# A change to a kernel

A Trainium2 kernel in raw Bass. Each change is traced through the code before it is run; then its result is given, and at the end why.

## The inputs

From the reference program:

~~~python
kernel_name = 'mk_early_fusion_d2_tok_img768_r4_1cc73a'
~~~

The reference program's inputs, by name, type and shape:

~~~text
x: float32 [16, 3, 84, 84]
txt: float32 [16, 128, 192]
L0_tok_W: float32 [192, 3, 16, 16]
L0_tok_b: float32 [192]
L0_tok_alpha_w: float32 []
L0_tok_alpha_a: float32 []
L0_attn_W: float32 [4, 192, 192]
L0_attn_b: float32 [4, 192]
L0_attn_bn_gamma: float32 [4, 192]
L0_attn_bn_beta: float32 [4, 192]
L0_attn_bn_mean: float32 [4, 192]
L0_attn_bn_var: float32 [4, 192]
L0_ffn_phi: float32 [192, 32, 32]
L0_ffn_scale: float32 [1]
L0_ffn_w1: float32 [32, 192, 768]
L0_ffn_b1: float32 [32, 768]
L0_ffn_w2: float32 [32, 768, 192]
L0_ffn_b2: float32 [32, 192]
L1_attn_ln_w: float32 [192]
L1_attn_w_comp: float32 [192, 128]
L1_attn_w_qkv: float32 [128, 576]
L1_attn_w_reso: float32 [128, 48]
L1_attn_qn_w: float32 [16]
L1_attn_kn_w: float32 [16]
L1_attn_w_outgate: float32 [128, 192]
L1_attn_head_decay: float32 [12]
L1_attn_temperature: float32 [1]
L1_attn_w_proj: float32 [192, 192]
L1_attn_memn_w: float32 [192]
L1_attn_ffn_ln_w: float32 [192]
L1_attn_w1: float32 [192, 512]
L1_attn_w2: float32 [192, 512]
L1_attn_w3: float32 [512, 192]
L1_ffn_w_router: float32 [8, 192]
L1_ffn_expert_bias: float32 [8]
L1_ffn_Wg: float32 [8, 384, 192]
L1_ffn_Wu: float32 [8, 384, 192]
L1_ffn_Wd: float32 [8, 192, 384]
L1_ffn_sg: float32 [384, 192]
L1_ffn_su: float32 [384, 192]
L1_ffn_sd: float32 [192, 384]
~~~

## The kernel

This version passes the check below. Parts that the changes do not touch are left out, as marked.

~~~python
import concourse.bass as bass
from concourse import mybir
from contextlib import ExitStack
FP32 = mybir.dt.float32
F32R = mybir.dt.float32r
BF16 = mybir.dt.bfloat16
U32 = mybir.dt.uint32
I32 = mybir.dt.int32
ALU = mybir.AluOpType
ACT = mybir.ActivationFunctionType
AXX = mybir.AxisListType.X
B = 16
D = 192
DC = 96
NPATCH = 25
NTXT = 128
N = NPATCH + NTXT
# ... lines 18 to 21 left out
E0, S0, H0 = 32, 32, 768
SLOTS = E0 * S0
NG = SLOTS // 128
HEADS, DH = 12, 16
E1, F1 = 8, 384
ROUND = 1.5 * 2.0 ** 23
TM = 102
# ... lines 29 to 36 left out
TILE_AT = (NPATCH, 0)
TILE_ROWS = (NTXT, NPATCH)
D_AT = (0, 128)
D_ROWS = (128, D - 128)
# ... lines 41 to 50 left out
        self.before = self.n
# ... lines 52 to 67 left out
def patches(nc, t, psum):
    KC = KPATCH // 128
    with ExitStack() as ctx:
        def sb(name, shape, dt=FP32):
            return ctx.enter_context(nc.sbuf_tensor("tok_" + name, shape, dt))
# ... lines 73 to 90 left out
        def _(sp):
# ... lines 92 to 100 left out
            sp.dma_start(t["h_dram"][:, NPATCH:N, :], t["txt"]).then_inc(s["txt_copied"], 16)
            for q in range(4):
                sp.wait_ge(s["scaled"], q + 1)
                for k in range(4):
                    sp.dma_start(t["h_dram"][4 * q + k, 0:NPATCH, :],
                                 emb[NPATCH * k:NPATCH * k + NPATCH, q, :]).then_inc(s["stored"], 16)
            sp.wait_ge(s["stored"], 16 * 16)
            sp.wait_ge(s["txt_copied"], 16)
        @block.vector
        def _(dve):
# ... lines 111 to 114 left out
            def quantise(src, dst, ra, out_sem):
                ch.link(nc.vector.tensor_scalar(src, src, ra, -128.0, ALU.mult, ALU.max))
                ch.link(nc.vector.tensor_scalar(src, src, 127.0, ROUND, ALU.min, ALU.add))
                nc.vector.tensor_scalar(dst, src, -ROUND, None, ALU.add).then_inc(out_sem, 1)
# ... lines 119 to 128 left out
        def _(pe):
# ... lines 130 to 139 left out
            for k in range(KC):
                pe.wait_ge(s["evacuated"], KC + k - 1)
                for px in range(5):
                    src = imgq[:, px, 8 * k:8 * k + 8, :].rearrange("p r j -> p (r j)")
# ... lines 144 to 153 left out
        def _(act):
            for k in range(KC):
                act.wait_ge(s["turned"], k + 1)
                nc.scalar.copy(wT[:, k, :], turn_ps[k % 2][:, 0:D]).then_inc(s["evacuated"], 1)
# ... lines 158 to 161 left out
def spiking_attention(nc, t, psum):
    TURNS = B // 2
    with ExitStack() as ctx:
        def sb(name, shape, dt=FP32):
            return ctx.enter_context(nc.sbuf_tensor("spk_" + name, shape, dt))
# ... lines 167 to 172 left out
        ones = sb("ones", [DC, 128])
# ... lines 174 to 186 left out
        xs = sb("xs", [DC, 2, 2, N])
# ... lines 188 to 193 left out
        xn = sb("xn", [128, 4, D])
# ... lines 195 to 209 left out
        def _(sp):
# ... lines 211 to 215 left out
            def load(dst, sem, i, u):
# ... lines 217 to 220 left out
            def store_h1(i):
                sp.wait_ge(s["h1_ready"], i + 1)
                for b in range(2):
                    sp.dma_start(t["h1_dram"][2 * i + b, NPATCH:N, :], h1[:, 2 * b, :]).then_inc(s["h1_out"], 16)
                    sp.dma_start(t["h1_dram"][2 * i + b, 0:NPATCH, :], h1[0:NPATCH, 2 * b + 1, :]).then_inc(s["h1_out"], 16)
            def store_xn(i):
                sp.wait_ge(s["xn_ready"], i + 1)
                for b in range(2):
                    sp.dma_start(t["xn_dram"][2 * i + b, NPATCH:N, :], xn[:, 2 * b, :]).then_inc(s["xn_out"], 16)
                    sp.dma_start(t["xn_dram"][2 * i + b, 0:NPATCH, :], xn[0:NPATCH, 2 * b + 1, :]).then_inc(s["xn_out"], 16)
# ... lines 231 to 282 left out
        def _(dve):
            ch = Chain(dve, s["chain"], s["passed"])
            nc.vector.memset(ones[:, :], 1.0).then_inc(s["ones_ready"], 1)
# ... lines 286 to 294 left out
            nc.vector.tensor_tensor(thr_d[:, :, :], ident[0:DC, 0:DC].unsqueeze(1).to_broadcast([DC, 6, DC]),
                                    thr_c[:, 2:8].unsqueeze(2).to_broadcast([DC, 6, DC]), ALU.mult).then_inc(s["thr_ready"], 1)
            nc.vector.tensor_tensor(wrow[:, :, :], wrow[:, :, :],
                                    inv_c[:, :].unsqueeze(2).to_broadcast([DC, 8, D]), ALU.mult).then_inc(s["wrow_ready"], 1)
# ... lines 299 to 334 left out
            def make_xs(i):
                dve.wait_ge(s["xa_ps"], i + 1)
                dve.wait_ge(s["sp_ps"], i)
                for c in range(2):
                    st = nc.vector.tensor_scalar(xs[:, c, :, :], psum[0:DC, 5 + c, 0:2 * N].rearrange("p (b n) -> p b n", b=2),
# ... lines 340 to 348 left out
            def make_kv(i):
                dve.wait_ge(s["kv_ps"], i + 1)
                dve.wait_ge(s["kvh_ps"], i)
                nc.vector.tensor_tensor(kv[:, :, :], psum[:, 4:8, 0:2 * D],
                                        thr_r[:, 0:2 * D].unsqueeze(1).to_broadcast([128, 4, 2 * D]),
                                        ALU.is_ge).then_inc(s["kv_ready"], 1)
            def residual(i, u, k):
                dve.wait_ge(s["sp_ps"], i + 1)
                nc.vector.tensor_tensor(spike[:, :, :], psum[:, 0:2, 0:2 * D].rearrange("p k (a d) -> p k a d", a=2),
                                        thr_r[:, 2 * D:3 * D].unsqueeze(1).unsqueeze(1).to_broadcast([128, 2, 2, D]),
# ... lines 359 to 403 left out
        def _(act):
# ... lines 405 to 407 left out
            nc.scalar.copy(thr_r[:, :].rearrange("p (k n) -> p k n", k=2), psum[:, 4:6, 0:3 * DC]).then_inc(s["thr_out"], 1)
            for c in range(2):
                act.wait_ge(s["w_turned"], c + 1)
                nc.scalar.copy(wT[:, c, :].rearrange("p (k o) -> p k o", k=2),
                               psum[0:DC, 2 * c:2 * c + 2, 0:4 * DC]).then_inc(s["w_out"], 1)
            def copy_yT(i):
                act.wait_ge(s["yT_ps"], i + 1)
                act.wait_ge(s["kv_ps"], i)
                nc.scalar.copy(yT[:, :, :, :], psum[0:DC, 0:2, 0:2 * N].rearrange("p c (b n) -> p c b n", b=2)).then_inc(s["yT_ready"], 1)
            def copy_xnT(i):
                act.wait_ge(s["xnT_ps"], i + 1)
                act.wait_ge(s["xnT_out"], i * 32)
                nc.scalar.copy(xnT[:, :, :, :], psum[0:DC, 2:4, 0:2 * N].rearrange("p c (b n) -> p c b n", b=2)).then_inc(s["xnT_ready"], 1)
# ... lines 421 to 428 left out
        def _(pe):
            pe.wait_ge(s["ones_ready"], 1)
            pe.wait_ge(s["thr_ready"], 1)
            for k in range(2):
                mm = nc.tensor.matmul(psum[:, 4 + k, 0:3 * DC], ones[:, :], thr_d[:, 3 * k:3 * k + 3, :].rearrange("p a b -> p (a b)"),
# ... lines 434 to 443 left out
            def turned(src, bank):
                for c in range(2):
                    for b in range(2):
                        for tile in range(2):
                            rows, at = TILE_ROWS[tile], b * N + TILE_AT[tile]
                            mm = nc.tensor.transpose(psum[0:DC, bank + c, at:at + rows],
                                                     src[0:rows, 2 * b + tile, c * DC:c * DC + DC], ident[0:rows, 0:rows])
# ... lines 451 to 486 left out
            def project_kv(i, middle):
                pe.wait_ge(s["kv_ready"], i)
                for n, j in enumerate((3, 0, 1, 2)):
# ... lines 490 to 493 left out
                    at = TILE_AT[j % 2]
                    for c in range(2):
                        mm = nc.tensor.matmul(psum[:, 4 + j, 0:2 * D], yT[:, c, j // 2, at:at + 128],
                                              wT[:, c, D:3 * D], start=(c == 0), stop=(c == 1))
                mm.then_inc(s["kv_ps"], 1)
            def turn_xn(i, latest):
# ... lines 500 to 502 left out
                turned(xn, 2).then_inc(s["xnT_ps"], 1)
            def spikes(i, latest):
                pe.wait_ge(s["xs_ready"], i + 1)
                pe.wait_ge(s["yT_ready"], latest)
                for j in range(4):
                    at = TILE_AT[j % 2]
                    for c in range(2):
                        mm = nc.tensor.matmul(psum[:, j // 2, (j % 2) * D:(j % 2) * D + D], xs[:, c, j // 2, at:at + 128],
# ... lines 511 to 522 left out
                if middle:
                    spikes(i - 1, i + 1)
            turns(pe, turn)
            product_kv(TURNS - 1)
            attend(TURNS - 1)
            turn_xn(TURNS - 2, TURNS)
            pe.wait_ge(s["spike_ready"], TURNS - 1)
            spikes(TURNS - 1, TURNS)
            turn_xn(TURNS - 1, TURNS)
def dispatch(nc, t, psum, slotsT):
    HALF = 512
    GROUP = 4
    TILES = B + B // GROUP
    with ExitStack() as ctx:
# ... lines 537 to 553 stand in the diff
        se = sb("se", [128, E0])
        rse = sb("rse", [128, E0])
        sg = sb("sg", [128, E0])
        z = sb("z", [128, 1])
        kc = sb("kc", [128, 2, E0])
# ... lines 559 to 573 stand in the diff
        def _(sp):
            sp.dma_start(ident[:, :], t["ident"]).then_inc(s["consts_in"], 16)
            phi = t["ffn_phi"].rearrange("d e s -> d (e s)")
            sp.dma_start(phin[:, 0, :], phi[0:128, :]).then_inc(s["consts_in"], 16)
            for half in range(2):
                sp.dma_start(phin[64 * half:64 * half + 64, 1, :], phi[128:D, :]).then_inc(s["consts_in"], 16)
            sp.dma_start(scale[:, :], row_bc(t["ffn_scale"], 128)).then_inc(s["consts_in"], 16)
            def load_turned(T):
                u, b, q = T % 2, batch_of(T), T // (GROUP + 1)
                if b is None:
                    def dst(lo, hi, c):
                        return xnT[lo:hi, u, c, :].rearrange("p (r n) -> p r n", r=GROUP)[:, :, 0:NPATCH]
                    rows = t["xnT_dram"][GROUP * q:GROUP * q + GROUP, :, :, :].rearrange("b c p n -> (c p) b n")[:, :, 0:NPATCH]
                else:
                    def dst(lo, hi, c):
                        return xnT[lo:hi, u, c, :]
                    rows = t["xnT_dram"][b, :, :, :].rearrange("c p n -> (c p) n")[:, NPATCH:N]
                sp.dma_start(dst(0, 128, 0), rows[0:128]).then_inc(t_in[u], 16)
                for half in range(2):
                    sp.dma_start(dst(64 * half, 64 * half + 64, 1), rows[128:D]).then_inc(t_in[u], 16)
# ... lines 594 to 607 stand in the diff
                if b is None:
                    for r in range(GROUP):
                        sp.dma_start(t["cwT_dram"][GROUP * q + r, :, :, 0:NPATCH].rearrange("g p n -> p g n"),
                                     cwT[:, u, :, 32 * r:32 * r + NPATCH]).then_inc(stored[u], 16)
# ... lines 612 to 617 stand in the diff
            for T in range(TILES):
                if T + 2 < TILES:
# ... lines 620 to 625 stand in the diff
            for u in range(2):
                sp.wait_ge(stored[u], 16 * stores_upto(TILES - 2 + u))
        @block.vector
        def _(dve):
            ch = Chain(dve, s["chain"])
            nc.vector.memset(xnT[:, 0, :, :], 0.0).then_inc(s["cleared"], 1)
            nc.vector.memset(ones[:, :], 1.0).then_inc(s["ones_ready"], 1)
            dve.wait_ge(s["consts_in"], 80)
            nc.vector.tensor_tensor(sq, phin[:, :, :], phin[:, :, :], ALU.mult).then_inc(s["sq_ready"], 1)
            dve.wait_ge(s["norm_ps"], 1)
            nc.vector.tensor_scalar(nrm, psum[:, 0:2, :].rearrange("p a b -> p (a b)"), 1e-24, None, ALU.max).then_inc(s["norm2"], 1)
            dve.wait_ge(s["root"], 1)
            ch.link(nc.vector.reciprocal(nrm, nrm))
            ch.link(nc.vector.tensor_scalar(nrm, nrm, scale[:, :], None, ALU.mult))
            ch.link(nc.vector.tensor_tensor(phin[:, :, :], phin[:, :, :], nrm.unsqueeze(1).to_broadcast([128, 2, SLOTS]), ALU.mult))
            nc.vector.tensor_copy(phins[:, 0:3:2, :], phin[:, :, :]).then_inc(s["phin_hi"], 1)
            dve.wait_ge(s["phin_hi"], 1)
            nc.vector.tensor_tensor(phins[:, 1, :], phin[:, 0, :], phins[:, 0, :].bitcast(FP32), ALU.subtract).then_inc(s["phin_ready"], 1)
            nc.vector.tensor_tensor(phins[64:128, 2, :], phin[64:128, 1, :], phins[64:128, 2, :].bitcast(FP32),
                                    ALU.subtract).then_inc(s["phin_ready"], 1)
            def rest(T):
                u = T % 2
                dve.wait_ge(s["xn_hi"], T + 1)
# ... lines 649 to 655 stand in the diff
                ch.link(nc.vector.tensor_reduce(m[:, :], lg, AXX, ALU.max))
                if T >= 2:
                    dve.wait_ge(s["cwT_ps"], T - 1)
                nc.vector.tensor_tensor(ev, lg, m[:, :].unsqueeze(2).to_broadcast([128, E0, S0]), ALU.subtract).then_inc(s["shifted"], 1)
                ch.link(nc.vector.tensor_reduce(top[:, :], m[:, :], AXX, ALU.max))
                if T:
                    dve.wait_ge(s["gexped"], T)
                nc.vector.tensor_scalar(mg[:, :], m[:, :], top[:, :], None, ALU.subtract).then_inc(s["mg_ready"], 1)
                if T + 1 < TILES:
                    rest(T + 1)
                dve.wait_ge(s["exped"], T + 1)
                ch.link(nc.vector.tensor_reduce(se[:, :], ev, AXX, ALU.add))
                dve.wait_ge(s["gexped"], T + 1)
                nc.vector.reciprocal(rse[:, :], se[:, :])
                ch.link(nc.vector.tensor_tensor(sg[:, :], se[:, :], mg[:, :], ALU.mult))
# ... lines 671 to 693 stand in the diff
        def _(act):
            act.wait_ge(s["norm2"], 1)
            nc.scalar.activation(nrm, nrm, ACT.Sqrt).then_inc(s["root"], 1)
            def round_off(T):
                u = T % 2
                act.wait_ge(t_in[u], 48 * (T // 2) + 48)
                if T >= 2:
                    act.wait_ge(s["logits"], T - 1)
                nc.scalar.copy(xnTs[:, u, 0, :, :], xnT[:, u, :, :]).then_inc(s["xn_hi"], 1)
            def softmax(T):
                act.wait_ge(s["shifted"], T + 1)
# ... lines 705 to 710 stand in the diff
                if c:
                    nc.scalar.copy(slotsT[D_ROWS[c]:2 * D_ROWS[c], c, :, b, :], src)
                nc.scalar.copy(slotsT[0:D_ROWS[c], c, :, b, :], src).then_inc(s["slots_out"], 1)
            def copy_cwT(T):
                act.wait_ge(s["cwT_ps"], T + 1)
                if T >= 2:
                    act.wait_ge(stored[T % 2], 16 * stores_upto(T - 2))
                nc.scalar.copy(cwT[:, T % 2, :, :], psum[:, 2:4, :].rearrange("p k (g n) -> p (k g) n", n=128)).then_inc(s["cwT_out"], 1)
            round_off(0)
            for T in range(TILES + 1):
                if T + 1 < TILES:
                    round_off(T + 1)
                if T < TILES:
                    softmax(T)
                if T:
                    b = batch_of(T - 1)
# ... lines 727 to 732 stand in the diff
        def _(pe):
            pe.wait_ge(s["ones_ready"], 1)
            pe.wait_ge(s["sq_ready"], 1)
            for k in range(2):
                for c in range(2):
                    rows = D_ROWS[c]
                    mm = nc.tensor.matmul(psum[:, k, :], ones[0:rows, :], sq[0:rows, c, k * HALF:k * HALF + HALF],
                                          start=(c == 0), stop=(c == 1))
            mm.then_inc(s["norm_ps"], 1)
            pe.wait_ge(s["phin_ready"], 2)
            def logits(T):
                u = T % 2
                pe.wait_ge(s["xn_lo"], T + 1)
                if T:
                    pe.wait_ge(s["shifted"], T)
                for k in range(2):
                    parts = ((1, 1, 2), (0, 0, 1), (0, 1, 0), (1, 0, 2), (0, 0, 0))
                    for n, (c, xp, fp) in enumerate(parts):
                        mm = nc.tensor.matmul(psum[:, k, :], xnTs[:, u, xp, c, :], phins[:, fp, k * HALF:k * HALF + HALF],
# ... lines 752 to 770 stand in the diff
                if T:
                    pe.wait_ge(s["cwT_out"], T)
                for g in range(NG):
                    mm = nc.tensor.transpose(psum[:, 2 + g // 4, 128 * (g % 4):128 * (g % 4) + 128],
                                             e[:, T % 2, 128 * g:128 * g + 128], ident[:, :])
                mm.then_inc(s["cwT_ps"], 1)
            for T in range(TILES + 1):
                if T < TILES:
                    logits(T)
                if T:
                    full = batch_of(T - 1) is not None
                    if full:
                        slots(T - 1, 0)
                    turn_cw(T - 1)
                    if full:
                        slots(T - 1, 1)
def soft_experts(nc, t, psum, slotsT):
    HJ = H0 // 128
    ROWS = B * S0
    with ExitStack() as ctx:
        def sb(name, shape, dt=FP32):
            return ctx.enter_context(nc.sbuf_tensor("exp_" + name, shape, dt))
        ident = sb("ident", [128, 128])
        b1rows = sb("b1rows", [DC, 2, 128])
        b1T = sb("b1T", [128, E0 * HJ])
# ... lines 796 to 802 left out
        s = phase_sems(ctx, nc, "exp", "consts_in b1_ps b1_ready w1_in0 w1_in1 w2_in0 w2_in1 h_ps h_ready o_ps o_ready0 o_ready1 stored0 stored1 "
# ... lines 804 to 806 left out
        w1_in, w2_in, stored = (s["w1_in0"], s["w1_in1"]), (s["w2_in0"], s["w2_in1"]), (s["stored0"], s["stored1"])
        eo_view = t["eo_dram"].rearrange("(t q) k d -> q k t d", q=4)
        def run(eng, turn):
            turn(0, 0, 0, 0)
            with eng.Fori(0, E0 // 2 - 1) as pair:
                turn(pair * 2 + 1, 1, pair, pair)
                turn(pair * 2 + 2, 0, pair + 1, pair)
            turn(E0 - 1, 1, E0 // 2 - 1, E0 // 2 - 1)
        @block.sync
        def _(sp):
# ... lines 817 to 836 left out
            with sp.Fori(0, E0 // 2 - 2) as pair:
# ... lines 838 to 841 left out
            next_w1(E0 - 3, 1)
            next_w2(E0 - 4, 0)
            next_w2(E0 - 3, 1)
        @block.gpsimd
        def _(pool):
            def turn(e, u, k, before):
                pool.wait_ge(s["o_ready0"], e + 1)
                pool.wait_ge(s["o_ready1"], e + 1)
                for q in range(4):
                    pool.dma_start(eo_view[q, bass.ds(e * S0, S0), :, :], eo[S0 * q:S0 * q + S0, u, :, :]).then_inc(stored[u], 16)
            run(pool, turn)
            for u in range(2):
                pool.wait_ge(stored[u], 64 * (E0 // 2))
        @block.scalar
        def _(act):
            act.wait_ge(s["b1_ps"], 1)
            nc.scalar.copy(b1T[:, :], psum[:, 0, 0:E0 * HJ]).then_inc(s["b1_ready"], 1)
            act.wait_ge(s["b1_ready"], 1)
            def round_off(e, u, k):
                act.wait_ge(w1_in[u], 48 * k + 48)
                act.wait_ge(s["h_ps"], HJ * e)
                nc.scalar.copy(w1s[:, 0:3:2, :], w1[:, u, :, :]).then_inc(s["hi_ready"], 1)
                nc.scalar.copy(sls[:, 0, :, :], slotsT[:, :, e, :, :].rearrange("p c b s -> p c (b s)")).then_inc(s["hi_ready"], 1)
            round_off(0, 0, 0)
            def turn(e, u, k, before):
# ... lines 867 to 872 left out
                if not (isinstance(e, int) and e == E0 - 1):
# ... lines 874 to 876 left out
        def _(dve):
            def rest(e, u):
                dve.wait_ge(s["hi_ready"], 2 * e + 1)
                nc.vector.tensor_tensor(w1s[:, 1, :], w1[:, u, 0, :], w1s[:, 0, :].bitcast(FP32), ALU.subtract).then_inc(s["lo_ready"], 1)
                nc.vector.tensor_tensor(w1s[64:128, 2, :], w1[64:128, u, 1, :], w1s[64:128, 2, :].bitcast(FP32),
                                        ALU.subtract).then_inc(s["lo_ready"], 1)
                dve.wait_ge(s["hi_ready"], 2 * e + 2)
                nc.vector.tensor_tensor(sls[:, 1, :, :], slotsT[:, :, e, :, :].rearrange("p c b s -> p c (b s)"),
                                        sls[:, 0, :, :].bitcast(FP32), ALU.subtract).then_inc(s["lo_ready"], 1)
            rest(0, 0)
            def outputs(e, u, k):
                dve.wait_ge(w2_in[u], 32 * k + 32)
                dve.wait_ge(stored[u], 64 * k)
                for n in range(2):
                    dve.wait_ge(s["o_ps"], 2 * e + n + 1)
                    nc.vector.tensor_tensor(eo[:, u, 2 * n:2 * n + 2, :],
                                            psum[:, 6 + n, 0:2 * D].rearrange("p (a d) -> p a d", a=2),
                                            b2[:, u, :].unsqueeze(1).to_broadcast([128, 2, D]), ALU.add).then_inc(o_ready[n], 1)
            def turn(e, u, k, before):
                if not (isinstance(e, int) and e == E0 - 1):
# ... lines 897 to 900 left out
            outputs(E0 - 1, 1, E0 // 2 - 1)
        @block.tensor
        def _(pe):
# ... lines 904 to 908 left out
            def hidden(e, u, k):
                pe.wait_ge(s["lo_ready"], 3 * e + 3)
                for j in range(HJ):
# ... lines 912 to 914 left out
                    for n, (wp, xp, c) in enumerate(parts):
# ... lines 916 to 918 left out
            def output(e, u, k):
                pe.wait_ge(w2_in[u], 32 * k + 32)
                pe.wait_ge(s["h_ready"], HJ * e + HJ)
                for n in range(2):
                    pe.wait_ge(o_ready[n], e)
                    for a in range(2):
                        for j in range(HJ):
                            at = 128 * (2 * n + a)
                            mm = nc.tensor.matmul(psum[:, 6 + n, a * D:a * D + D], hT[:, u, j, at:at + 128], w2[:, u, j, :],
# ... lines 928 to 934 left out
            output(E0 - 1, 1, E0 // 2 - 1)
def soft_mixture(nc, t, psum):
    with nc.sbuf_tensor("slotsT", [128, 2, E0, B, S0], FP32) as slotsT:
        dispatch(nc, t, psum, slotsT)
        soft_experts(nc, t, psum, slotsT)
def combine(nc, t, psum, th, wguT, wdT):
    RESO = 4 * HEADS
    with ExitStack() as ctx:
        def sb(name, shape, dt=FP32):
            return ctx.enter_context(nc.sbuf_tensor("cmb_" + name, shape, dt))
# ... lines 945 to 976 left out
        def _(sp):
# ... lines 978 to 982 left out
            def store(b):
                sp.wait_ge(s["h2_ready"], b + 1)
                sp.dma_start(t["h2_dram"][b, NPATCH:N, :], h2[:, 0, :]).then_inc(s["h2_stored"], 16)
                sp.dma_start(t["h2_dram"][b, 0:NPATCH, :], h2[0:NPATCH, 1, :]).then_inc(s["h2_stored"], 16)
                sp.wait_ge(s["y_ready"], b + 1)
                sp.dma_start(t["y3_dram"][b, NPATCH:N, :], y[:, 0, :]).then_inc(s["y_stored"], 16)
                sp.dma_start(t["y3_dram"][b, 0:NPATCH, :], y[0:NPATCH, 1, :]).then_inc(s["y_stored"], 16)
# ... lines 990 to 1060 left out
        def _(act):
# ... lines 1062 to 1065 left out
            def copy_gu(e, n):
                act.wait_ge(s["wt_ps"], 3 * e + n + 2)
                nc.scalar.copy(wguT[:, bass.ds(e, 1), n, :, :].rearrange("p x c f -> p (x c) f"), psum[0:DC, 6:8, 0:F1]).then_inc(s["wt_out"], 1)
            def copy_d(e):
                act.wait_ge(s["wt_ps"], 3 * e + 1)
                nc.scalar.copy(wdT[:, bass.ds(e, 1), 0:2, :].rearrange("p x j d -> p (x j) d"), psum[:, 6, 0:2 * D].rearrange("p (j d) -> p j d", j=2))
                nc.scalar.copy(wdT[:, bass.ds(e, 1), 2, :].rearrange("p x d -> p (x d)"), psum[:, 7, 0:D]).then_inc(s["wt_out"], 1)
            load_weights(0)
            def turn(b, u, k):
                act.wait_ge(s["xrT_ps"], b + 1)
                act.wait_ge(s["lat_ps"], b)
                nc.scalar.copy(xrT[:, :, :], psum[0:DC, 2:4, 0:N]).then_inc(s["xrT_ready"], 1)
# ... lines 1078 to 1093 left out
        def _(pe):
            def product(b, u, k, tile, groups):
# ... lines 1096 to 1098 left out
                at = TILE_AT[tile]
# ... lines 1100 to 1104 left out
            def turned(b):
                pe.wait_ge(s["xr_ready"], b + 1)
                pe.wait_ge(s["xrT_ready"], b)
                for c in range(2):
                    for tile in range(2):
                        rows, at = TILE_ROWS[tile], TILE_AT[tile]
# ... lines 1111 to 1120 left out
            def resonance(b):
                pe.wait_ge(s["lat_ready"], b + 1)
                pe.wait_ge(s["th_ready"], b)
                for tile in range(2):
                    at = TILE_AT[tile]
# ... lines 1126 to 1136 left out
            def turn_d(e):
                pe.wait_ge(s["d_in"], 16 * e + 16)
                pe.wait_ge(s["wt_out"], 3 * e)
                for j in range(FJ):
                    for c in range(2):
                        at = (j % 2) * D + c * DC
# ... lines 1143 to 1172 left out
    def sb(name, shape, dt=FP32):
        return ctx.enter_context(nc.sbuf_tensor("gat_" + name, shape, dt))
# ... lines 1175 to 1237 left out
def decay_attention(nc, t, psum, th, vgate, decay, h3, wguT, wdT):
    NHG = HEADS // 4
    QK = 2 * D
    with ExitStack() as ctx:
        def sb(name, shape, dt=FP32):
            return ctx.enter_context(nc.sbuf_tensor("dec_" + name, shape, dt))
        ident = sb("ident", [128, 128])
        half = sb("half", [128, 2])
        ones = sb("ones", [128, 16])
# ... lines 1247 to 1260 left out
        sq = sb("sq", [128, 2, QK])
# ... lines 1262 to 1278 left out
        at_ = sb("at", [128, 4, NHG, 128])
# ... lines 1280 to 1331 left out
        def _(sp):
            gates_load(sp)
            for dst, src in ((ident[:, :], t["ident"]), (causal[:, :], t["causal"]), (causal_b[:, :], t["causal_b"]),
                             (cosw[:, :, 0, :], t["cos"]), (cosw[:, :, 1, :], t["cos"]), (sinw[:, :, 0, :], t["sin"]), (sinw[:, :, 1, :], t["sin"]),
                             (wqkv[:, :], t["attn_w_qkv"]), (wog[:, :], t["attn_w_outgate"])):
                sp.dma_start(dst, src).then_inc(s["consts_in"], 16)
# ... lines 1338 to 1342 left out
            for r in range(4):
                lo = 32 * r
                sp.dma_start(wproj[lo:lo + DH, :, :], t["attn_w_proj"].rearrange("(g r d) k -> r d g k", r=4, d=DH)[r]).then_inc(s["consts_in"], 16)
            for g in range(NHG):
                for r in range(4):
                    at = (4 * g + r) * DH
# ... lines 1349 to 1371 left out
            for dst, of in ((w1[:, :, :], t["attn_w1"].rearrange("(c p) k -> p c k", p=DC)),
                            (w2[:, :, :], t["attn_w2"].rearrange("(c p) k -> p c k", p=DC)),
                            (w3[:, :, :], t["attn_w3"].rearrange("(j p) k -> p j k", p=128))):
                sp.dma_start(dst, of).then_inc(s["w_in"], 16)
            sp.dma_start(nwt[:, :], t["attn_ffn_ln_w"].rearrange("(c p) -> p c", p=DC), allow_slow_non_contiguous=True).then_inc(s["w_in"], 16)
            sp.wait_ge(s["blank_ready"], 3)
            sp.dma_start(sorted_rows(t).rearrange("(t p) w -> p t w", p=128),
                         blank[:, :].unsqueeze(1).to_broadcast([128, RT, ROWW])).then_inc(s["blanked"], 16)
# ... lines 1380 to 1410 left out
        def _(pool):
# ... lines 1412 to 1422 left out
            def front(b):
                pool.wait_ge(s["qk_out"], 2 * b + 2)
                pool.wait_ge(s["qm_ready"], b)
                for tile in range(2):
                    for k in range(2):
                        src = qk[:, tile, :].rearrange("p (a h d) -> p a h d", a=2, d=DH)[:, :, :, 8 - 8 * k:16 - 8 * k]
                        dst = qb[:, tile, :].rearrange("p (a h d) -> p a h d", a=2, d=DH)[:, :, :, 8 * k:8 * k + 8]
# ... lines 1430 to 1476 left out
        def _(dve):
# ... lines 1478 to 1524 left out
            def front3(b, u):
# ... lines 1526 to 1533 left out
                nc.vector.tensor_tensor(by_tile(kr[:, :, :]), qkf[:, :, HEADS:2 * HEADS, 0:DH],
                                        vgate[:, B, :, :].unsqueeze(3).to_broadcast([128, 2, HEADS, DH]), ALU.mult).then_inc(s["kr_ready"], 1)
# ... lines 1536 to 1543 left out
            def front5(b):
# ... lines 1545 to 1548 left out
                nc.vector.tensor_tensor(qkf[:, :, 0:HEADS, 0:DH], by_tile(qp[:, :, :]),
                                        den[:, :, :].unsqueeze(3).to_broadcast([128, 2, HEADS, DH]), ALU.mult).then_inc(s["qkf_ready"], 1)
# ... lines 1551 to 1557 left out
            def mask_patches(b):
                dve.wait_ge(s["scp_ps"], b + 1)
                nc.vector.tensor_tensor(ap_[:, :, :], psum[:, 1, 0:NHG * N].rearrange("p (g n) -> p g n", g=NHG),
                                        causal_b[:, :].unsqueeze(1).to_broadcast([128, NHG, N]), ALU.mult).then_inc(s["masked_p"], 1)
# ... lines 1562 to 1652 left out
        def _(act):
# ... lines 1654 to 1662 left out
            nc.scalar.copy(wdT[:, E1, 2, :], psum[:, 3, 0:D]).then_inc(s["wt_out"], 1)
            act.wait_ge(s["zeroed"], 3)
            def evacuate(b):
# ... lines 1666 to 1675 left out
                nc.scalar.activation(sq[:, :, :], qk[:, :, :], ACT.Square).then_inc(s["sq_ready"], 1)
            def turned_q(b):
                act.wait_ge(s["qT_ps"], b + 1)
                act.wait_ge(s["scp_ps"], b)
                nc.scalar.copy(qkT[:, 0, :, :], psum[:, 0, 0:NHG * N].rearrange("p (g n) -> p g n", g=NHG)).then_inc(s["qT_ready"], 1)
            def turned_k(b):
                act.wait_ge(s["turned"], b + 1)
                nc.scalar.copy(qkT[:, 1, :, :], psum[:, 2, 0:NHG * N].rearrange("p (g n) -> p g n", g=NHG)).then_inc(s["qkT_ready"], 1)
                for r in range(4):
                    lo = 32 * r
# ... lines 1686 to 1697 left out
            def output(b):
# ... lines 1699 to 1701 left out
                nc.scalar.copy(oT[:, :, :], ov).then_inc(s["oT_ready"], 1)
# ... lines 1703 to 1713 left out
            def copy_xrT(f):
                act.wait_ge(s["xrT_ps"], f + 1)
                act.wait_ge(s["gu_ps"], 2 * f)
                nc.scalar.copy(xrT[:, :, :], psum[0:DC, 0, 0:2 * N].rearrange("p (c n) -> p c n", c=2)).then_inc(s["xrT_ready"], 1)
# ... lines 1718 to 1759 left out
        def _(pe):
# ... lines 1761 to 1772 left out
            for j in range(FJ):
                for c in range(2):
                    at = (j % 2) * D + c * DC
# ... lines 1776 to 1778 left out
            def project(b, u, k):
# ... lines 1780 to 1786 left out
                for tile in range(2):
                    at = TILE_AT[tile]
# ... lines 1789 to 1796 left out
            def turn_qk(b, a):
                pe.wait_ge(s["qkf_ready"], b + 1)
                pe.wait_ge(s["qk_out"], 2 * B if last(b) else 2 * b + 3 + a)
                for g in range(NHG):
                    for tile in range(2):
                        rows, at = TILE_ROWS[tile], g * N + TILE_AT[tile]
# ... lines 1803 to 1806 left out
            def scores(b, half_):
# ... lines 1808 to 1813 left out
                for g in range(NHG):
                    for r in (2 * half_, 2 * half_ + 1):
                        lo = 32 * r
# ... lines 1817 to 1827 left out
            def values(b, u):
# ... lines 1829 to 1833 left out
                for g in range(NHG):
                    nc.tensor.matmul(psum[:, 3, g * N:g * N + N], vgb[:, u, g, :, :].rearrange("p r d -> p (r d)"), ap_[:, g, :],
                                     start=True, stop=False, skip_group_check=True)
                    for r in range(4):
                        lo = 32 * r
# ... lines 1839 to 1841 left out
            def sums(b):
# ... lines 1843 to 1849 left out
                nc.tensor.matmul(psum[:, 2, D:2 * D], causal_b[0:NPATCH, 0:128], kr[0:NPATCH, 1, :], start=True, stop=True).then_inc(s["kc_ps"], 1)
# ... lines 1851 to 1855 left out
            def sums_turned(b):
                pe.wait_ge(s["ssr_ready"], b + 1)
                for tile in range(2):
                    at = TILE_AT[tile]
                    mm = nc.tensor.matmul(psum[:, 1, 160 + tile:161 + tile], ssr[:, at:at + 128], part[:, :], start=True, stop=True)
                mm.then_inc(s["ss_ps"], 1)
            def proj(b):
                for tile in range(2):
                    at = TILE_AT[tile]
# ... lines 1865 to 1868 left out
            def turn_x(f):
                pe.wait_ge(s["xr_ready"], f + 1)
                for c in range(2):
                    for tile in range(2):
                        rows, at = TILE_ROWS[tile], c * N + TILE_AT[tile]
# ... lines 1874 to 1888 left out
            def down(f, masked):
# ... lines 1890 to 1893 left out
                for tile in range(2):
                    at = TILE_AT[tile]
# ... lines 1896 to 1954 left out
        def sb(name, shape):
            return ctx.enter_context(nc.sbuf_tensor("l1_" + name, shape, FP32))
# ... lines 1957 to 1964 left out
ROWW = 196
# ... lines 1966 to 1970 left out
def routed_mixture(nc, t, psum, h3, wguT, wdT):
    S = E1
    with ExitStack() as ctx:
        def sb(name, shape, dt=FP32):
            return ctx.enter_context(nc.sbuf_tensor("moe_" + name, shape, dt))
        ident = sb("ident", [128, 128])
        causal = sb("causal", [128, 128])
        ones = sb("ones", [128, 128])
        half = sb("half", [128, NT])
        before = sb("before", [128, E1, E1])
# ... lines 1981 to 2012 left out
        xs = sb("xs", [128, 3, ROWW])
# ... lines 2014 to 2036 left out
        def _(sp):
            for dst, src in ((ident[:, :], t["ident"]), (before[:, :, :], t["before"].unsqueeze(0).to_broadcast([128, E1, E1])),
                             (ebias[:, :], row_bc(t["ffn_expert_bias"], 128)), (wr[:, :], t["ffn_w_router"]),
                             (causal[:, :], t["causal"])):
                sp.dma_start(dst, src).then_inc(s["consts_in"], 16)
            def load(i):
# ... lines 2043 to 2046 left out
                sp.dma_start(xs[:, i % 3, :], rows_d[128 * i:128 * i + 128, :]).then_inc(xs_in[i % 3], 16)
# ... lines 2048 to 2065 left out
        def _(pool):
# ... lines 2067 to 2081 left out
            for i in range(RT):
# ... lines 2083 to 2085 left out
                nc.gpsimd.tensor_copy(goes[:, u, :], xs[:, i % 3, D:D + 1]).then_inc(s["goes_ready"], 1)
# ... lines 2087 to 2091 left out
        def _(dve):
# ... lines 2093 to 2102 left out
            for k in range(NT):
                dve.wait_ge(s["rstd_ready"], 1 if k < PER else 2)
                nc.vector.tensor_scalar(row[:, k, 0:D], h3[:, k, :], mv[:, k, 0:1], rstd[:, k:k + 1],
                                        ALU.subtract, ALU.mult).then_inc(s["y_ready"], 1)
# ... lines 2107 to 2251 left out
        def _(pe):
# ... lines 2253 to 2288 left out
            def output(k):
                pe.wait_ge(s["h_ready"], k * FJ + FJ)
                pe.wait_ge(s["rows_ready"], 1)
                for m in range(2):
                    if k:
                        pe.wait_ge(o_used[m], k)
                    for a in range(2):
                        at = (2 * m + a) * TM
# ... lines 2297 to 2357 left out
        def sb(name, shape):
            return ctx.enter_context(nc.sbuf_tensor("ff_" + name, shape, FP32))
# ... lines 2360 to 2413 left out
~~~

## The check

Each version is built for the chip and then run in the instruction-level simulator with its race detector on. The run must end, and the outputs must be finite and agree with the reference within bounds. A version can fail by a data race, a semaphore race, a deadlock, NaN or inf, wrong values, a read of memory that it has not written, or a refusal by the build. The simulator fills memory that was never written with NaN and refuses most reads of bytes that still belong to an earlier tile.

## Change 1, to the kernel above

~~~diff
--- before.py
+++ after.py
@@ -537,17 +537,20 @@
         def sb(name, shape, dt=FP32):
             return ctx.enter_context(nc.sbuf_tensor("dsp_" + name, shape, dt))
         ident = sb("ident", [128, 128])
-        ones = sb("ones", [128, 128])
-        phin = sb("phin", [128, 2, SLOTS])
         phins = sb("phins", [128, 3, SLOTS], F32R)
         scale = sb("scale", [128, 1])
-        xn = sb("xn", [128, 3, D])
-        xnp = sb("xnp", [128, 2, D])
+        xn = sb("xn", [128, 2, D])
+        xnp = sb("xnp", [128, D])
+        xs = sb("xs", [128, 2, 2, D], F32R)
+        xps = sb("xps", [128, 2, D], F32R)
         xnT = sb("xnT", [128, 2, 2, 128])
         xnTs = sb("xnTs", [128, 2, 2, 2, 128], F32R)
         e = sb("e", [128, 2, SLOTS])
-        dw = sb("dw", [128, 2, SLOTS])
-        dwp = sb("dwp", [128, 2, SLOTS])
+        dw = sb("dw", [128, SLOTS])
+        dws = sb("dws", [128, 2, 2, SLOTS], F32R)
+        dps = sb("dps", [128, 2, SLOTS], F32R)
+        dstk = sb("dstk", [96, 2, SLOTS], F32R)
+        xstk = sb("xstk", [96, 2, D], F32R)
         m = sb("m", [128, E0])
         top = sb("top", [128, 1])
         mg = sb("mg", [128, E0])
@@ -559,15 +562,22 @@
         cwT = sb("cwT", [128, 2, NG, 128])
         s = phase_sems(ctx, nc, "dsp", "consts_in ones_ready cleared sq_ready norm_ps norm2 root phin_ready logits shifted mg_ready exped gexped "
                  "dw_ready kc_ready cw_ready slots_ps slots_out cwT_ps cwT_out stored0 stored1 chain "
-                 "phin_hi xn_hi xn_lo t_in0 t_in1 xn_in0 xn_in1 xn_in2 xnp_in0 xnp_in1")
+                 "phin_hi dw_hi dw_lo x_hi x_split stack_clear stk_in0 stk_in1 xn_hi xn_lo t_in0 t_in1 xn_in0 xn_in1 xnp_in")
         block = ctx.enter_context(nc.Block())
-        t_in, xnp_in, stored = (s["t_in0"], s["t_in1"]), (s["xnp_in0"], s["xnp_in1"]), (s["stored0"], s["stored1"])
-        xn_in = (s["xn_in0"], s["xn_in1"], s["xn_in2"])
-        sq = dw[:, :, :]
-        nrm = dwp[:, 0, :]
+        t_in, stored = (s["t_in0"], s["t_in1"]), (s["stored0"], s["stored1"])
+        xn_in = (s["xn_in0"], s["xn_in1"])
+        stk_in = (s["stk_in0"], s["stk_in1"])
+        ones = dps[:, 0, 0:128].bitcast(FP32)
+        phin = cwT[:, :, :, :].rearrange("p u g n -> p u (g n)")
+        sq = e[:, :, :]
+        nrm = dw[:, :]
         def batch_of(T):
             q, i = divmod(T, GROUP + 1)
             return None if i == 0 else GROUP * q + i - 1
+        def tile_of(b):
+            return b + b // GROUP + 1
+        def stacked_upto(b, i):
+            return 96 * len([x for x in range(b + 1) if x % 2 == i])
         def stores_upto(T):
             return sum(GROUP if batch_of(x) is None else 1 for x in range(T % 2, T + 1, 2))
         @block.sync
@@ -594,14 +604,23 @@
             def load_rows(T):
                 b, q = batch_of(T), T // (GROUP + 1)
                 if b is None:
-                    if q >= 2:
-                        sp.wait_ge(s["slots_ps"], 2 * GROUP * (q - 1))
+                    if q:
+                        sp.wait_ge(s["x_split"], T - 4)
                     for r in range(GROUP):
-                        sp.dma_start(xnp[32 * r:32 * r + NPATCH, q % 2, :], t["xn_dram"][GROUP * q + r, 0:NPATCH, :]).then_inc(xnp_in[q % 2], 16)
+                        sp.dma_start(xnp[32 * r:32 * r + NPATCH, :], t["xn_dram"][GROUP * q + r, 0:NPATCH, :]).then_inc(s["xnp_in"], 16)
                 else:
-                    if b >= 3:
-                        sp.wait_ge(s["slots_ps"], 2 * (b - 3) + 2)
-                    sp.dma_start(xn[:, b % 3, :], t["xn_dram"][b, NPATCH:N, :]).then_inc(xn_in[b % 3], 16)
+                    if b >= 2:
+                        sp.wait_ge(s["x_split"], tile_of(b - 2) + 1)
+                    sp.dma_start(xn[:, b % 2, :], t["xn_dram"][b, NPATCH:N, :]).then_inc(xn_in[b % 2], 16)
+            def stack(b):
+                q, lo, i = b // GROUP, 32 * (b % GROUP), b % 2
+                sp.wait_ge(s["dw_lo"], 5 * q + 1)
+                sp.wait_ge(s["x_split"], 5 * q + 1)
+                if b >= 2:
+                    sp.wait_ge(s["slots_ps"], 2 * (b - 2) + 2)
+                for n, (xpart, dpart) in enumerate(((0, 0), (1, 0), (0, 1))):
+                    sp.dma_start(dstk[32 * n:32 * n + NPATCH, i, :].bitcast(FP32), dps[lo:lo + NPATCH, dpart, :].bitcast(FP32)).then_inc(stk_in[i], 16)
+                    sp.dma_start(xstk[32 * n:32 * n + NPATCH, i, :].bitcast(FP32), xps[lo:lo + NPATCH, xpart, :].bitcast(FP32)).then_inc(stk_in[i], 16)
             def store(T):
                 u, b, q = T % 2, batch_of(T), T // (GROUP + 1)
                 sp.wait_ge(s["cwT_out"], T + 1)
@@ -612,6 +631,7 @@
                 else:
                     sp.dma_start(t["cwT_dram"][b, :, :, NPATCH:N].rearrange("g p n -> p g n"), cwT[:, u, :, :]).then_inc(stored[u], 16)
             sp.wait_ge(s["cleared"], 1)
+            sp.wait_ge(s["stack_clear"], 2)
             for T in range(2):
                 load_turned(T)
                 load_rows(T)
@@ -620,6 +640,8 @@
                     sp.wait_ge(s["xn_lo"], T + 1)
                     load_turned(T + 2)
                     load_rows(T + 2)
+                if batch_of(T) is not None:
+                    stack(batch_of(T))
                 if T >= 1:
                     store(T - 1)
             store(TILES - 1)
@@ -649,7 +671,7 @@
                 nc.vector.tensor_tensor(xnTs[:, u, 1, :, :], xnT[:, u, :, :], xnTs[:, u, 0, :, :].bitcast(FP32), ALU.subtract).then_inc(s["xn_lo"], 1)
             rest(0)
             for T in range(TILES):
-                u, b, q = T % 2, batch_of(T), T // (GROUP + 1)
+                u = T % 2
                 lg = psum[:, 0:2, :].rearrange("p k (e s) -> p (k e) s", s=S0)
                 ev = e[:, u, :].rearrange("p (e s) -> p e s", s=S0)
                 dve.wait_ge(s["logits"], T + 1)
@@ -671,23 +693,38 @@
                 ch.link(nc.vector.tensor_reduce(z[:, :], sg[:, :], AXX, ALU.add))
                 ch.link(nc.vector.reciprocal(z[:, :], z[:, :]))
                 nc.vector.tensor_scalar(kc[:, u, :], mg[:, :], z[:, :], None, ALU.mult).then_inc(s["kc_ready"], 1)
-                if b is None:
-                    if q >= 2:
-                        dve.wait_ge(s["slots_ps"], 2 * GROUP * (q - 1))
-                    dst = dwp[:, q % 2, :]
-                else:
-                    if b >= 2:
-                        dve.wait_ge(s["slots_ps"], 2 * (b - 2) + 2)
-                    dst = dw[:, b % 2, :]
-                nc.vector.tensor_tensor(dst.rearrange("p (e s) -> p e s", s=S0), ev, rse[:, :].unsqueeze(2).to_broadcast([128, E0, S0]),
+                if T:
+                    dve.wait_ge(s["dw_lo"], T)
+                nc.vector.tensor_tensor(dw[:, :].rearrange("p (e s) -> p e s", s=S0), ev, rse[:, :].unsqueeze(2).to_broadcast([128, E0, S0]),
                                         ALU.mult).then_inc(s["dw_ready"], 1)
                 dve.wait_ge(s["dw_ready"], T + 1)
         @block.gpsimd
         def _(pool):
+            nc.gpsimd.memset(dstk[:, :, :].bitcast(FP32), 0.0).then_inc(s["stack_clear"], 1)
+            nc.gpsimd.memset(xstk[:, :, :].bitcast(FP32), 0.0).then_inc(s["stack_clear"], 1)
+            def split_rows(T):
+                b, q = batch_of(T), T // (GROUP + 1)
+                if b is None:
+                    pool.wait_ge(s["xnp_in"], 64 * q + 64)
+                    for i in range(2):
+                        if q:
+                            pool.wait_ge(stk_in[i], stacked_upto(GROUP * q - 1, i))
+                    src, hi, lo = xnp[:, :], xps[:, 0, :], xps[:, 1, :]
+                else:
+                    pool.wait_ge(xn_in[b % 2], 16 * (b // 2) + 16)
+                    if b >= 2:
+                        pool.wait_ge(s["slots_ps"], 2 * (b - 2) + 2)
+                    src, hi, lo = xn[:, b % 2, :], xs[:, b % 2, 0, :], xs[:, b % 2, 1, :]
+                nc.gpsimd.tensor_copy(hi, src).then_inc(s["x_hi"], 1)
+                pool.wait_ge(s["x_hi"], T + 1)
+                nc.gpsimd.tensor_tensor(lo, src, hi.bitcast(FP32), ALU.subtract).then_inc(s["x_split"], 1)
             for T in range(TILES):
-                u = T % 2
+                u, b = T % 2, batch_of(T)
+                split_rows(T)
+                hi, lo = (dps[:, 0, :], dps[:, 1, :]) if b is None else (dws[:, b % 2, 0, :], dws[:, b % 2, 1, :])
+                pool.wait_ge(s["dw_hi"], T + 1)
+                nc.gpsimd.tensor_tensor(lo, dw[:, :], hi.bitcast(FP32), ALU.subtract).then_inc(s["dw_lo"], 1)
                 pool.wait_ge(s["kc_ready"], T + 1)
-                pool.wait_ge(s["dw_ready"], T + 1)
                 ev = e[:, u, :].rearrange("p (e s) -> p e s", s=S0)
                 nc.gpsimd.tensor_tensor(ev, ev, kc[:, u, :].unsqueeze(2).to_broadcast([128, E0, S0]), ALU.mult).then_inc(s["cw_ready"], 1)
         @block.scalar
@@ -705,6 +742,19 @@
                 nc.scalar.activation(e[:, T % 2, :], e[:, T % 2, :], ACT.Exp).then_inc(s["exped"], 1)
                 act.wait_ge(s["mg_ready"], T + 1)
                 nc.scalar.activation(mg[:, :], mg[:, :], ACT.Exp).then_inc(s["gexped"], 1)
+            def round_weights(T):
+                b, q = batch_of(T), T // (GROUP + 1)
+                act.wait_ge(s["dw_ready"], T + 1)
+                if b is None:
+                    for i in range(2):
+                        if q:
+                            act.wait_ge(stk_in[i], stacked_upto(GROUP * q - 1, i))
+                    hi = dps[:, 0, :]
+                else:
+                    if b >= 2:
+                        act.wait_ge(s["slots_ps"], 2 * (b - 2) + 2)
+                    hi = dws[:, b % 2, 0, :]
+                nc.scalar.copy(hi, dw[:, :]).then_inc(s["dw_hi"], 1)
             def copy_slots(b, c):
                 act.wait_ge(s["slots_ps"], 2 * b + c + 1)
                 src = psum[0:D_ROWS[c], 4 + 2 * c:6 + 2 * c, :].rearrange("p k (e s) -> p (k e) s", s=S0)
@@ -727,6 +777,9 @@
                     if b is not None:
                         copy_slots(b, 0)
                     copy_cwT(T - 1)
+                if T < TILES:
+                    round_weights(T)
+                if T:
                     if b is not None:
                         copy_slots(b, 1)
         @block.tensor
@@ -752,19 +805,19 @@
                                               start=(n == 0), stop=(n == len(parts) - 1))
                 mm.then_inc(s["logits"], 1)
             def slots(T, c):
-                b, q = batch_of(T), T // (GROUP + 1)
-                lo = 32 * (b % GROUP)
+                b = batch_of(T)
                 if c == 0:
-                    pe.wait_ge(xn_in[b % 3], 16 * (b // 3) + 16)
-                    pe.wait_ge(xnp_in[q % 2], 64 * (q // 2) + 64)
-                    pe.wait_ge(s["dw_ready"], T + 1)
+                    pe.wait_ge(s["x_split"], T + 1)
+                    pe.wait_ge(stk_in[b % 2], stacked_upto(b, b % 2))
+                    pe.wait_ge(s["dw_lo"], T + 1)
                 if b:
                     pe.wait_ge(s["slots_out"], 2 * b - 1 + c)
+                cols = slice(D_AT[c], D_AT[c] + D_ROWS[c])
                 for k in range(2):
-                    at, dst = k * HALF, psum[0:D_ROWS[c], 4 + 2 * c + k, :]
-                    nc.tensor.matmul(dst, xn[:, b % 3, D_AT[c]:D_AT[c] + D_ROWS[c]], dw[:, b % 2, at:at + HALF], start=True, stop=False)
-                    mm = nc.tensor.matmul(dst, xnp[lo:lo + NPATCH, q % 2, D_AT[c]:D_AT[c] + D_ROWS[c]],
-                                          dwp[lo:lo + NPATCH, q % 2, at:at + HALF], start=False, stop=True)
+                    at, dst = slice(k * HALF, k * HALF + HALF), psum[0:D_ROWS[c], 4 + 2 * c + k, :]
+                    for n, (xpart, dpart) in enumerate(((1, 0), (0, 1), (0, 0))):
+                        nc.tensor.matmul(dst, xs[:, b % 2, xpart, cols], dws[:, b % 2, dpart, at], start=(n == 0), stop=False)
+                    mm = nc.tensor.matmul(dst, xstk[:, b % 2, cols], dstk[:, b % 2, at], start=False, stop=True)
                 mm.then_inc(s["slots_ps"], 1)
             def turn_cw(T):
                 pe.wait_ge(s["cw_ready"], T + 1)
~~~

### Trace

1. The diff, in order.
- Tiles: `xn` goes to 2 slots and `xnp` to [128, D]. New are `xs`, `xps`, `dws`, `dps`, `dstk`, `xstk` (all F32R). `dw` goes to one slot and `dwp` leaves.
- Aliases: `ones` lies on `dps[:, 0, 0:128]`, `phin` on `cwT`, `sq` on `e`, `nrm` on `dw`.
- Semaphores: `dw_hi dw_lo x_hi x_split stack_clear stk_in0 stk_in1 xnp_in` are added.
- Sync: new waits in `load_rows`, a new `stack(b)`, and a start wait on `stack_clear`.
- DVE: one `dw`, guarded by `dw_lo`.
- Pool: two memsets, `split_rows`, the low part of the weights, and the `dw_ready` wait removed.
- ACT: `round_weights`. PE: `slots` runs three split products plus one 96-row product per bank.

2. Space, since the tile list grew. `slotsT` takes 2*32*16*32*4 = 131072 bytes per partition. The dispatch tiles are:
- ident 512, phins 12288, scale 4, xn 1536, xnp 768, xs 3072, xps 1536, xnT 2048, xnTs 4096, e 8192, dw 4096
- dws 16384, dps 8192, dstk 8192, xstk 1536, cwT 8192
- m, mg, se, rse, sg 640, kc 256, top and z 8

They sum to 81548, and with `slotsT` to 212620. The Trainium skill's page on SBUF gives about 208 KiB usable, about 212,800, which leaves about 200 bytes. Padding the three 4-byte tiles to 32 adds 84. It fits narrowly, provided nothing unseen is held.

3. Does an alias get overwritten early?
- `phin` on `cwT`: ACT first writes `cwT` after `cwT_ps` 1. That follows PE's `wait_ge(s["phin_ready"], 2)`, so both subtracts that read `phin` have finished.
- `ones` on `dps`: `round_weights(0)` waits `dw_ready` 1. DVE reached it after `norm_ps`, which ends the matmuls that read `ones`.
- `sq` on `e`: the first shift into `e` is after `logits` 1, behind the same `norm_ps`.
- `nrm` on `dw`: the last reader is the chained multiply into `phin` on DVE, long before T=0 writes `dw`.
All four are ordered.

4. Single `dw`. At T=1 DVE waits `dw_lo` 1. Pool's subtract for T=0 waited `dw_hi` 1, so both readers are done. For the removed Pool wait: is DVE's read of `ev` for `dw` over before Pool multiplies `ev` in place? Pool waits `dw_hi` T+1, ACT raised it after `dw_ready` T+1, and that increment sits on the DVE read. Closed.

5. `xs` and `dws` slots. For b=2 (T=3) Pool waits `slots_ps` 2 before writing `xs[:, 0]`; ACT waits the same before `dws[:, 0, 0]`; Pool's low part follows `dw_hi`. Both products of b=0 are over. PE waits `x_split` T+1 and `dw_lo` T+1, the latter implying `dw_hi`. Ordered.

6. `xps` and `dps` across groups. At T=5 Pool waits `stk_in[0]` for `stacked_upto(3, 0)` = 192 and `stk_in[1]` for 192. ACT waits the same before `dps[:, 0, :]`. Each stack issues 6 DMAs, 96 per batch, and batches 0 and 2 make 192. Could two stacks of one semaphore be in flight together? `stack(2)` waits `slots_ps` 2, and PE had waited `stk_in[0]` 96 for that product. No mixing of increments.

7. Loads. For b=2, `xn[:, 0]` is reloaded after `x_split` `tile_of(0)+1` = 2, when Pool has read it. For T=5, `xnp` is reloaded after `x_split` 1. `xnp_in` gets 4*16 = 64 per group against waits of 64q+64. For T=15 the load waits `x_split` 11, that of T=10. Correct.

8. Cycle check.
- Trip T=0: ACT rounds `dw` after `softmax(0)`, and Pool has split rows loaded before the loop.
- Sync T=1: `stack(0)` waits `dw_lo` 1 and `x_split` 1, which need no later load.
- Sync T=4: it loads tile 6 (`x_split` 4), then `stack(3)` waits `slots_ps` 4, given by PE's iteration 3. Pool at T=5 needs stack 3, and nothing behind `slots_ps` 4 needs Pool's T=5.
- ACT places `round_weights(T)` between `copy_slots(b, 0)` and `copy_slots(b, 1)`. At T=6 (b=4) it waits `slots_ps` 6, from b=2, already passed.
- Last: T=19, b=15, `stack(15)` waits `slots_ps` 28, from b=13 at tile 17. No cycle appears.

9. Arithmetic of the stack. Blocks at 0, 32 and 64 pair (x hi, d hi), (x lo, d hi), (x hi, d lo). Rows 25 to 31 of each block are zeroed by Pool's memsets, and Sync waits `stack_clear` 2 before any load. The 96-row matmul therefore reads only written bytes. Whether the builder accepts F32R operands filled through a `bitcast(FP32)` DMA is unprinted; the Trainium skill does not say.

10. Who writes all of what Pool reads in `split_rows`? For b None, `src` is `xnp[:, :]`, 128 partitions by 192 columns. The only writer is `sp.dma_start(xnp[32 * r:32 * r + NPATCH, :], ...)` with NPATCH = 25 and r = 0..3. It covers partitions 0–24, 32–56, 64–88 and 96–120. Partitions 25–31, 57–63, 89–95 and 121–127 have no writer.

11. Does a memset close it? Pool clears `dstk` and `xstk` only; DVE's memsets write `xnT[:, 0]` (0.0) and `ones` (1.0). Neither touches `xnp`, and no alias covers it. Before the change the tile was read only as `xnp[lo:lo + NPATCH, ...]`, so the gaps were never read. Now `nc.gpsimd.tensor_copy(hi, src)` at T=0 reads all 28 gap partitions, and the subtract reads them again.

12. Could an earlier phase have left finite bytes there? `xnp` is allocated after the 128 KiB `slotsT`, so if allocation grows upward it sits above 128 KiB. Whether the two earlier phases reached so high is in lines left out. Even then the bytes would be another tile's leftovers. The stack DMAs take only `lo:lo + NPATCH`, so the gap values never reach an output; the fault is the read itself.

13. Forecast. Races, counts and cycles close. The first tile's `tensor_copy` over all of `xnp`, on every schedule, reads 28 partitions nobody writes, and the check should stop there. The residual chances are that stale finite bytes lie there unnoticed, or that the build objects to space or to the bitcast F32R operands.

Verdict before the run: it reads memory that it has not written, or goes out of bounds (chance of passing: 14 in 100).

### Result

The version read memory that it had not written, or went out of bounds.

~~~text
RuntimeError: Attempt to read data for sbuf tensor dsp_xnp (id: 53) accessed memory that's partially uninitialized
~~~

## Trying a fix

Steps 10 to 13 found this. `dsp_xnp` is the `xnp` of `split_rows`, and "partially uninitialized" fits its 28 partitions without a writer. They must be written once, before the first rows arrive; clearing them on Pool under `stack_clear` keeps one full-height copy per tile.

~~~diff
--- before.py
+++ after.py
@@ -632,5 +632,5 @@
                     sp.dma_start(t["cwT_dram"][b, :, :, NPATCH:N].rearrange("g p n -> p g n"), cwT[:, u, :, :]).then_inc(stored[u], 16)
             sp.wait_ge(s["cleared"], 1)
-            sp.wait_ge(s["stack_clear"], 2)
+            sp.wait_ge(s["stack_clear"], 3)
             for T in range(2):
                 load_turned(T)
@@ -703,4 +703,5 @@
             nc.gpsimd.memset(dstk[:, :, :].bitcast(FP32), 0.0).then_inc(s["stack_clear"], 1)
             nc.gpsimd.memset(xstk[:, :, :].bitcast(FP32), 0.0).then_inc(s["stack_clear"], 1)
+            nc.gpsimd.memset(xnp[:, :], 0.0).then_inc(s["stack_clear"], 1)
             def split_rows(T):
                 b, q = batch_of(T), T // (GROUP + 1)
~~~

Sync waits for all three clears before its first load, and Pool's copy follows `xnp_in`, so the clear, the row DMAs and the read are ordered. Later groups rewrite only their 25 rows per block, leaving the zeros. No space is added, and the count of 3 matches three Pool increments. The remaining risk is a fault hidden behind the first read, in the stack DMAs, the F32R products or the slot waits; recounting those waits showed none. Chance of passing: 85 in 100.

The patched version passed the check.

The run confirms that the clear removes the uninitialized read and that the build and simulator accept the rest; it was not run on a chip. The patch cures the fault and keeps the change whole; the row loads now also wait for a third clear. "Sync waits for all three clears before its first load" is false: `ident`, `phin` and `scale` load earlier. The clears need only come before the loads of `xnp` and of the stacks, and they do. "They must be written once" is too strong: a copy and subtract limited to the loaded rows would also avoid the read. No other printed place needs mending.

## Why change 1 failed

The deciding rule comes from the check: a copy or a subtract may not read bytes never written. Before the change, the slice `xnp[lo:lo + NPATCH, ...]` kept every read inside the loaded rows.

On a chip the code shows no harm from the gaps. Copy and subtract keep each partition's value in its own partition, and `stack` takes only `xps[lo:lo + NPATCH, ...]`, so gap values reach no product. Only the checker objects.

The trace in hindsight. The forecast was right. Steps 10 and 11 decided it, and they hold. Step 9 says that Sync waits `stack_clear` 2 before any load; that is false, since the loads of `ident`, `phin` and `scale` come before that wait. Its conclusion stands, because every stack DMA comes after it. Recounted, the tiles sum to 81548 bytes, with `slotsT` 212620, about 200 below about 212,800; the stack increments are 6 × 16 = 96 per batch.

Step 12's remark that `xnp` may sit above 128 KiB rested on a guess about allocation and left-out phases; the result shows that leftovers did not hide the read. The doubts in steps 2 and 9, on space and on F32R operands filled through a `bitcast(FP32)` DMA, are settled for the build and the simulator by the patched version, which keeps both and passes. Its pass also supports the race and cycle reasoning of steps 3 to 8, for the simulator only.

To carry over. When a read of a partly loaded tile is widened from the loaded row ranges to the whole tile, list the partitions its DMAs write and look for another write that covers the gaps and is ordered before the read, even if the gap values are later dropped. If that write also covers the loaded rows, it must be ordered before their DMAs.
